# A change to a kernel

A Trainium2 kernel in raw Bass. Each change is traced through the code before it is run; then its result is given, and at the end why.

## The inputs

From the reference program:

~~~python
kernel_name = 'mk_flamingo_gated_d4_seqx_r8_09cd13'
~~~

The reference program's inputs, by name, type and shape:

~~~text
x: float32 [8, 256, 128]
ctx_1024: float32 [8, 64, 128]
mask_Bx1xSxS2_ff0: float32 [8, 1, 256, 64]
g_xattn: float32 [4]
g_ffn: float32 [4]
L0_xattn_Wq: float32 [128, 128]
L0_xattn_bq: float32 [128]
L0_xattn_Wkv: float32 [128, 256]
L0_xattn_bkv: float32 [256]
L0_xattn_Wo: float32 [128, 128]
L0_xattn_bo: float32 [128]
L0_ffn_expert_sel: float32 [16, 128]
L0_ffn_keys: float32 [16, 128, 32]
L0_ffn_values: float32 [16, 32, 128]
L0_ffn_route_scale: float32 [1]
L1_xattn_Wq: float32 [128, 128]
L1_xattn_Wk: float32 [128, 128]
L1_xattn_Wv: float32 [128, 128]
L1_xattn_gate: float32 [1, 16, 1, 1]
L1_xattn_ln_g: float32 [128]
L1_xattn_ln_b: float32 [128]
L1_xattn_Wp: float32 [128, 128]
L1_xattn_bp: float32 [128]
L1_ffn_router_w: float32 [128, 8]
L1_ffn_w1: float32 [8, 128, 352]
L1_ffn_v1: float32 [8, 128, 352]
L1_ffn_w2: float32 [8, 352, 128]
L1_ffn_bias: float32 [128]
L2_xattn_Wq: float32 [128, 128]
L2_xattn_bq: float32 [128]
L2_xattn_Wk: float32 [128, 128]
L2_xattn_bk: float32 [128]
L2_xattn_Wv: float32 [128, 128]
L2_xattn_bv: float32 [128]
L2_xattn_Wo: float32 [128, 128]
L2_xattn_bo: float32 [128]
L2_ffn_w_gate: int32 [384, 128]
L2_ffn_w_up: int32 [384, 128]
L2_ffn_w_down: int32 [128, 384]
L3_xattn_Wq: float32 [128, 512]
L3_xattn_Wk: float32 [128, 512]
L3_xattn_Wv: float32 [128, 512]
L3_xattn_Wo: float32 [512, 128]
L3_xattn_bo: float32 [128]
L3_ffn_gate_w: float32 [128, 8]
L3_ffn_gate_bias: float32 [8]
L3_ffn_w_gate: float32 [8, 128, 64]
L3_ffn_w_up: float32 [8, 128, 64]
L3_ffn_w_down: float32 [8, 64, 128]
L3_ffn_sw_gate: float32 [128, 128]
L3_ffn_sw_up: float32 [128, 128]
L3_ffn_sw_down: float32 [128, 128]
~~~

## The kernel

This version passes the check below. Parts that the changes do not touch are left out, as marked.

~~~python
from contextlib import ExitStack
import concourse.bass as bass
from concourse import mybir
F32 = mybir.dt.float32
F32R = mybir.dt.float32r
BF16 = mybir.dt.bfloat16
I32 = mybir.dt.int32
ALU = mybir.AluOpType
ACT = mybir.ActivationFunctionType
AX_X = mybir.AxisListType.X
P = 128
B, S, D, S2 = 8, 256, 128, 64
NT = B * S // P
LN_EPS = 1e-5
H, HD = 16, 8
NG, GH = 4, 4
# ... lines 17 to 23 left out
TOK = 512
NI = B * S // TOK
# ... lines 26 to 38 left out
def settled(eng, sem):
    eng.sem_inc(sem["settled"], 1)
class Program:
    def __init__(self, nc, ctx, ins, out):
        self.nc, self.ins, self.out = nc, ins, out
        self.ctx = ctx
        sb = self.sb
        self.x = sb("x", [P, NT, D], F32)
        self.const = sb("const", [P, NCONST], F32)
        self.ctx_t2 = sb("ctx_t2", [P, B, 2, S2], F32)
# ... lines 49 to 54 left out
        self.st6 = sb("st6", [P, NT, 6], F32)
        self.eps = sb("eps", [P, NT], F32)
# ... lines 57 to 62 stand in the diff
        self.nsem += 1
        return self.nc.alloc_semaphore(name=f"s{self.nsem}_{name}")
    def sems(self, *names):
        return {name: self.sem(name) for name in names}
# ... lines 67 to 69 left out
    def id(self, n=P):
# ... lines 71 to 73 left out
def setup(pr):
    nc, ins = pr.nc, pr.ins
    with nc.cleanup_on_exit(), ExitStack() as scope:
# ... lines 77 to 79 left out
        turn = pr.bank[0]
        with nc.Block() as block:
            @block.sync
            def _(sp):
                sp.dma_start(pr.const[:], ins["const"]).then_inc(const_in, 16)
                sp.dma_start(tmp[:], ins["ctx_1024"].rearrange("(a b) s d -> (b s) a d", b=2)).then_inc(ctx_in, 16)
                xv = ins["x"].rearrange("b (t p) d -> p (b t) d", p=P)
                for h in range(2):
                    sp.dma_start(pr.x[:, 8 * h:8 * h + 8], xv[:, 8 * h:8 * h + 8]).then_inc(x_in, 16)
# ... lines 89 to 94 stand in the diff
                        (w[:, 1, 0], ins["L1_xattn_Wq"]), (w[:, 1, 1], ins["L1_xattn_Wk"]),
                        (w[:, 1, 2], ins["L1_xattn_Wv"]), (w[:, 1, 3], ins["L1_xattn_Wp"]),
# ... lines 97 to 102 stand in the diff
            def _(pe):
                pe.wait_ge(const_in, 16)
# ... lines 105 to 163 left out
FIRST_2 = (
    ("p_bias",), ("p_const",), ("p_moments", 0), ("p_wx", 1), ("p_bias_c",), ("p_zero",), ("mask_in", 0), ("p_wx", 0), ("p_kc", 0), ("scale", 0),
    ("mask", 0), ("keys", 0, 0), ("p_bo",), ("turn", 0), ("p_kc", 1), ("keys", 0, 1), ("proj", 0, 0), ("p_moments", 1), ("p_kc", 2), ("p_kc", 3),
    ("scores", 0, 0, 0), ("proj", 0, 1), ("p_vc", 0), ("keys", 0, 2), ("keys", 0, 3), ("scores", 0, 1, 0), ("maxima", 0, 0), ("p_vc", 1),
    ("proj", 0, 2),
# ... lines 169 to 175 stand in the diff
    nc, ins = pr.nc, pr.ins
    gated = own_keys
    n = f"L{layer}"
    NS = 5 if own_keys else 1
    U = NG * NS
    MASK_SCALE = -1e9 / scale
    with nc.cleanup_on_exit(), ExitStack() as scope:
        def sb(name, shape, dt=F32):
            return scope.enter_context(nc.sbuf_tensor(f"{n}_{name}", shape, dt))
        wf = sb("wf", [P, 4, D]) if gated else None
        wx = sb("wx", [P, 4, NG * P], F32R)
        kc_all = sb("kc_all", [P, NG, B, S2], F32R)
        kc = sb("kc", [P, NG, GH, S2], F32R)
# ... lines 189 to 195 stand in the diff
        bo = sb("bo", [P, D])
# ... lines 197 to 199 left out
        rstd = sb("rstd", [P, NT])
        xn = sb("xn", [P, 2, D])
        xt_hi = sb("xt_hi", [P, S], F32R)
        xt_lo = sb("xt_lo", [P, S], F32R)
# ... lines 204 to 241 left out
        sem = pr.sems("bias_dma", "bias_in", "bo_in", "gate_in", "mask_dma", "settled", "wf_turned", "wf_ready", "bias_spread", "bias_turned", "bias_ready", "wx_set",
                     "wx_ready", "kc_sum", "kc_hi", "kc_split", "vc_sum", "vc_kept", "vg_weights", "vg_sum", "vg_kept", "gate_tanh", "mx_zero", "pool_set",
                     "bo_gated", "ones_set", "const_set", "stats", "moments", "var_eps",
                     "rstd", "xn_ready", "xn_turned", "xt_hi", "xt_lo", "proj_done", "proj_hi", "qk_split", "kc_ready",
                     "sc_done", "sc_taken", "m_ready", "m_turned", "m_hi", "hq_ready", "m_split", "st_done", "exp_done", "v_proj",
                     "v_ready", "v_spread", "vc_ready", "pv_done", "ot_taken", "o_turned", "rc_ready", "o_norm", "o_stats", "o_moments", "o_round",
# ... lines 248 to 252 left out
        b_proj, b_turn, b_sc, b_st, b_mt, b_o = (pr.bank[0], pr.bank[1], pr.bank[2:4], pr.bank[4:6], pr.bank[6], pr.bank[7])
# ... lines 254 to 262 left out
        def passes(eng, does):
            for step, *at in first:
                if step in does:
                    does[step](*at)
            for v in range(-2, B + 3):
                for step, db, *at in table:
                    if step in does and 0 <= v + db < B and (step, v + db, *at) not in first:
                        does[step](v + db, *at)
        with nc.Block() as block:
            @block.sync
# ... lines 273 to 282 stand in the diff
                        sp.dma_start(bias_row[0:1, :, :].rearrange("a r d -> a (r d)")[:, at:at + m],
                                     ins[name].rearrange("(a n) -> a n", a=1)).then_inc(sem["bias_in"], 16)
                        at += m
                if gated:
                    sp.dma_start(gate_row[:], ins["L1_xattn_gate"].rearrange("a h b c -> (a h b c)").partition_broadcast(P)).then_inc(sem["gate_in"], 16)
# ... lines 288 to 293 stand in the diff
                                 ins["L0_ffn_values"].rearrange("(c e) h v -> (e h) c v", e=4)).then_inc(sem["w0_in"], 16)
                if own_keys:
                    def expert(e):
                        dst = raw[:, 0]
                        es = bass.ds(e, 1)
                        sp.dma_start(dst[:, 0:352].unsqueeze(1), ins["L1_ffn_w1"][es].rearrange("e p f -> p e f")).then_inc(sem["stage_in"], 16)
                        sp.dma_start(dst[:, 352:704].unsqueeze(1), ins["L1_ffn_v1"][es].rearrange("e p f -> p e f")).then_inc(sem["stage_in"], 16)
                        sp.dma_start(dst[:, 704:960].rearrange("p (e k v) -> p e k v", e=1, k=2),
                                     ins["L1_ffn_w2"][es, 0:256].rearrange("e (k p) v -> p e k v", p=P)).then_inc(sem["stage_in"], 16)
                        sp.dma_start(dst[0:96, 960:1088].unsqueeze(1), ins["L1_ffn_w2"][es, 256:352].rearrange("e p v -> p e v")).then_inc(sem["stage_in"], 16)
# ... lines 304 to 308 left out
            def _(pool):
                def p_moments(k):
                    cols = (slice(0, 2), slice(2, NT))[k]
                    pool.wait_ge(sem["moments"], k + 1)
                    pool.tensor_tensor(ve[:, cols], mv[:, cols, 1], pr.eps[:, cols], ALU.add).then_inc(sem["var_eps"], 1)
                    pool.wait_ge(sem["var_eps"], k + 1)
                    pool.tensor_tensor(rstd[:, cols], ve[:, cols], pr.neg_half[:, cols], ALU.pow).then_inc(sem["rstd"], 1)
# ... lines 316 to 343 left out
                def keys(b, g):
# ... lines 345 to 349 left out
                def values(b):
# ... lines 351 to 353 left out
                    src = vc_all[:, bass.ds(b, 1)].rearrange("p e (a s d) -> p (e a) s d", s=2, d=HD)
# ... lines 355 to 358 left out
                def spread(b):
                    values(b)
                    if own_keys:
# ... lines 362 to 364 left out
                        dst = vs[:].rearrange("p k (a s) c -> p k a (s c)", s=2)
                        for kt in range(2):
                            for s in range(2):
                                src = v_own[:, kt].rearrange("p (a s d) -> p a s d", s=2, d=HD)[:, :, s]
# ... lines 369 to 410 left out
            def _(pe):
                def p_wf():
                    if gated:
                        for i in range(4):
                            last = pe.transpose(b_sc[0][:, i * P:(i + 1) * P], w_raw[i], pr.id())
# ... lines 416 to 422 stand in the diff
                        pe.wait_ge(sem["wx_ready"], 2)
                    need(pe, sem["kc_split"], g - 1)
                    cols = slice(g * P, (g + 1) * P)
                    bank = b_st[g % 2]
                    pe.matmul(bank[:], wx[:, 2, cols], pr.ctx_hi[:], start=True, stop=False)
                    pe.matmul(bank[:], wx[:, 2, cols], pr.ctx_lo[:], start=False, stop=False)
                    pe.matmul(bank[:], wx[:, 3, cols], pr.ctx_hi[:], start=False, stop=True).then_inc(sem["kc_sum"], 1)
# ... lines 430 to 434 left out
                            pe.wait_ge(sem["bias_in"], 16 * {0: 3, 2: 4}[layer])
# ... lines 436 to 456 left out
                    need(pe, sem["xt_lo"], b)
# ... lines 458 to 467 left out
                def proj(b, g):
                    pe.wait_ge(sem["xt_lo"], b + 1)
# ... lines 470 to 472 left out
                    cols = slice(g * P, (g + 1) * P)
# ... lines 474 to 479 left out
                def scores(b, g, i):
# ... lines 481 to 501 left out
                def maxima(b, g):
# ... lines 503 to 512 left out
                def weights(b, g, i):
# ... lines 514 to 540 left out
                def values(b):
                    if own_keys:
                        need(pe, sem["x_done"], b - 1)
                        pe.wait_ge(sem["xt_lo"], b + 1)
# ... lines 545 to 547 left out
                def pv(b, o, i):
# ... lines 549 to 574 left out
                        pe.wait_ge(sem["xt_lo"], B)
# ... lines 576 to 578 left out
                        pe.wait_ge(sem["xt_lo"], b + 3)
# ... lines 580 to 670 left out
            def _(dve):
# ... lines 672 to 675 left out
                    last.then_inc(sem["moments"], 1)
# ... lines 677 to 693 left out
                def p_wx(i):
# ... lines 695 to 699 left out
                    if gated:
                        src, hi, lo = src[:, :, 0:3], hi[:, :, 0:3], lo[:, :, 0:3]
# ... lines 702 to 729 left out
                    dve.wait_ge(sem["rstd"], 1 if b == 0 else 2)
# ... lines 731 to 737 left out
                    dve.tensor_tensor(xt_lo[:], b_turn[:, 0:S], xt_hi[:].bitcast(F32), ALU.subtract).then_inc(sem["xt_lo"], 1)
# ... lines 739 to 744 left out
                def proj(b, g):
# ... lines 746 to 751 left out
                def scores(b, g, i):
# ... lines 753 to 755 left out
                    bank = b_sc[(at + i) % 2][:]
# ... lines 757 to 769 left out
                    dst = mx[:, g % 2].rearrange("p t j c -> p (t j) c")[:, :, at_row:at_row + 2]
# ... lines 771 to 776 left out
                def maxima(b, g):
# ... lines 778 to 820 left out
def attention3(pr):
    nc, ins = pr.nc, pr.ins
    scale = HD3 ** -0.5
    NC = 4
# ... lines 825 to 837 stand in the diff
        vb = sb("vb", [P, NC, 2, HD3])
        sel3 = sb("sel3", [P, NC, P], F32R)
# ... lines 840 to 842 left out
        rstd = sb("rstd", [P, NT])
        xn = sb("xn", [P, 2, D])
        xt_hi = sb("xt_hi", [P, S], F32R)
        xt_lo = sb("xt_lo", [P, S], F32R)
# ... lines 847 to 851 left out
        pt = sb("pt", [P, NC, S])
        rs = sb("rs", [P, S])
        hr = sb("hr", [P, S])
        rb = sb("rb", [P, 2, 512])
# ... lines 856 to 862 stand in the diff
        b_q, b_turn, b_sc, b_sum, b_st, b_o = (pr.bank[0], pr.bank[1], (pr.bank[2], pr.bank[6]), pr.bank[3], pr.bank[4:6], (pr.bank[7], pr.bank[3]))
        b_mt = b_sc[0]
        tg = pr.gates[:, 3:4]
        def passes(eng, does):
            for v in range(-2, B + 3):
                for step, db, *at in STEPS_3:
                    if step in does and 0 <= v + db < B:
                        does[step](v + db, *at)
# ... lines 871 to 880 stand in the diff
                for a, name in ((1536, "L3_ffn_sw_gate"), (1664, "L3_ffn_sw_up"), (1792, "L3_ffn_sw_down")):
                    sp.dma_start(raw3[:, a:a + P], ins[name]).then_inc(sem["w3_in"], 16)
            @block.gpsimd
            def _(pool):
                pool.wait_ge(sem["moments"], 1)
                pool.tensor_tensor(ve[:], mv[:, :, 1], pr.eps[:], ALU.add).then_inc(sem["var_eps"], 1)
                pool.wait_ge(sem["var_eps"], 1)
                pool.tensor_tensor(rstd[:], ve[:], pr.neg_half[:], ALU.pow).then_inc(sem["rstd"], 1)
# ... lines 889 to 898 stand in the diff
                    pool.tensor_tensor(xb, xb, bo[:].unsqueeze(1).to_broadcast([P, 2, D]), ALU.add).then_inc(sem["x_bias"], 1)
                def keys(b, h):
                    need(pool, sem["st_done"], b * 2 + (h - 1))
                    pairs = slice(2 * h, 2 * h + 2)
# ... lines 903 to 906 left out
                def split(b):
                    if isinstance(b, int) and b == 0:
                        pool.wait_ge(sem["w3_in"], 96)
                        pool.tensor_copy(pr.big_hi[:, 1152:1152 + 1920], raw3[:]).then_inc(sem["w3_hi"], 1)
                        pool.wait_ge(sem["w3_hi"], 1)
# ... lines 912 to 917 stand in the diff
                                                  pr.c("half")[:, s:s + 1].unsqueeze(2).to_broadcast([P, NC, HD3]), ALU.mult)
                    last.then_inc(sem["vb_ready"], 1)
                    split(b)
# ... lines 921 to 935 stand in the diff
                    pe.wait_ge(sem["xn_ready"], b + 1)
                    need(pe, sem["xt_lo"], b)
# ... lines 938 to 941 left out
                def proj(b, h):
                    pe.wait_ge(sem["xt_lo"], b + 1)
                    need(pe, sem["q_taken"], b * 2 + h)
                    for e in range(2):
                        cols = slice((2 * h + e) * P, (2 * h + e + 1) * P)
                        o = b_q[:, e * S:(e + 1) * S]
                        pe.matmul(o, wq_hi[:, cols], xt_hi[:], start=True, stop=False)
# ... lines 949 to 954 stand in the diff
                    if t == 0:
# ... lines 956 to 962 left out
                def maxima(b):
# ... lines 964 to 967 left out
                def weights(b, h):
# ... lines 969 to 976 left out
                def sums(b):
# ... lines 978 to 982 left out
                def pv(b, h):
# ... lines 984 to 993 left out
                def divide(b, h):
# ... lines 995 to 998 left out
                def y(b):
                    pe.wait_ge(sem["o_taken"], b * 2 + 2)
# ... lines 1001 to 1028 stand in the diff
                    act.copy(q[:, 2 * h:2 * h + 2].rearrange("p c s -> p (c s)"), b_q[:]).then_inc(sem["q_taken"], 1)
                def maxima(b):
                    act.wait_ge(sem["m_turned"], b + 1)
                    need(act, sem["m_split"], b)
                    act.activation(hm[:].bitcast(F32R), b_mt[:, 0:S], ACT.Copy, scale=pr.c("a16")).then_inc(sem["m_hi"], 1)
                def weights(b, h):
                    need(act, sem["o_done"], b * 2 + (h - 1))
                    act.wait_ge(sem["st_done"], b * 2 + h + 1)
                    act.activation(pt[:, 2 * h:2 * h + 2].rearrange("p c s -> p (c s)"), b_st[h][:], ACT.Exp, scale=scale).then_inc(sem["exp_done"], 1)
                def parts(b):
                    act.wait_ge(sem["r_ready"], b + 1)
                    need(act, sem["r_split"], b)
                    act.activation(hr[:].bitcast(F32R), rs[:], ACT.Copy, scale=pr.c("a16")).then_inc(sem["r_hi"], 1)
                def divide(b, h):
# ... lines 1043 to 1061 stand in the diff
                    need(dve, sem["xn_turned"], b)
                    for t in range(2):
                        tile = bass.ds(b * 2 + t, 1)
                        last = dve.tensor_scalar(xn[:, t:t + 1], pr.x[:, tile], mv[:, tile, 0], rstd[:, tile], ALU.subtract, ALU.mult)
                    last.then_inc(sem["xn_ready"], 1)
                def turn(b):
                    dve.wait_ge(sem["xt_hi"], b + 1)
                    need(dve, sem["q_done"], b * 2)
                    dve.tensor_tensor(xt_lo[:], b_turn[:, 0:S], xt_hi[:].bitcast(F32), ALU.subtract).then_inc(sem["xt_lo"], 1)
                def scores(b, t):
# ... lines 1072 to 1080 left out
                def maxima(b):
# ... lines 1082 to 1084 left out
                def sums(b):
# ... lines 1086 to 1088 left out
                def parts(b):
# ... lines 1090 to 1092 left out
                def divide(b, h):
# ... lines 1094 to 1104 left out
def ffn(pr, layer):
    nc, ins = pr.nc, pr.ins
# ... lines 1107 to 1109 left out
    E = {0: E0, 1: E1, 2: 0, 3: E3}[layer]
# ... lines 1111 to 1114 left out
    T = TOK // P
# ... lines 1116 to 1142 left out
    with nc.cleanup_on_exit(), ExitStack() as scope:
        def sb(name, shape, dt=F32):
            return scope.enter_context(nc.sbuf_tensor(f"{n}_{name}", shape, dt))
        mv = sb("mv", [P, NT, 2])
        ve = sb("ve", [P, NT])
        rstd = sb("rstd", [P, NT])
        xn = sb("xn", [P, T, D])
        xt_hi = sb("xt_hi", [P, NI, TOK], F32R)
        xt_lo = sb("xt_lo", [P, NI, TOK], F32R)
# ... lines 1152 to 1176 left out
        if layer == 0:
            sel_rows = sb("sel_rows", [E0, D])
# ... lines 1179 to 1185 stand in the diff
            gtop = sb("gtop", [P, T, 8])
            gwant = sb("gwant", [P, T, 8])
            gleft = sb("gleft", [P, T, NG3 + 8 - 2])
        sem = pr.sems("mask_dma", "loaded", "prep_pe", "prep_act", "prep_dve", "settled", "stats", "moments", "var_eps", "rstd", "xn_ready", "xn_turned",
# ... lines 1190 to 1195 left out
        b_y, b_turn = pr.bank[5], pr.bank[7]
        tg = pr.gates[:, 4 + layer:5 + layer]
        hi, lo = pr.big_hi, pr.big_lo
# ... lines 1199 to 1202 left out
        PREP_DVE = {0: 5, 1: 4, 2: 6, 3: 6}[layer]
        PREP_ACT = {0: 0, 1: 0, 2: 3, 3: 0}[layer]
        LOADED = 16 * {0: 2, 1: 2, 2: 3, 3: 2}[layer]
# ... lines 1206 to 1236 left out
        def passes(eng, does):
            def run(steps):
                for step, *at in steps:
                    if step in does:
                        does[step](*at)
            first = front(0)
            run([("moments", 0)] + first[0] + [("moments", 1)] + first[1] + [("moments", 2)])
            for stage in first[2:]:
                run(stage)
            run([("moments", 3)])
            run(order(0))
            for i in range(1, NI):
                run(order(i))
            run(flush)
        with nc.Block() as block:
            @block.sync
            def _(sp):
                if layer == 0:
                    loads = ((sel_rows[:], ins["L0_ffn_expert_sel"]), (extra[:, 0:1], ins["L0_ffn_route_scale"].partition_broadcast(P)))
# ... lines 1256 to 1264 stand in the diff
                    sp.dma_start(dst, src).then_inc(sem["loaded"], 16)
                if layer == 1:
                    for h in range(2):
                        sp.dma_start(pr.mask2[:, :, h], ins["mask_Bx1xSxS2_ff0"].rearrange("b a (t p) s -> p (b a t) s", p=P)).then_inc(sem["mask_dma"], 16)
                    sp.wait_ge(sem["mask_dma"], 32)
            @block.gpsimd
            def _(pool):
                def moments(i):
                    cols = slice(i * T, i * T + T)
                    pool.wait_ge(sem["moments"], i + 1)
                    pool.tensor_tensor(ve[:, cols], mv[:, cols, 1], pr.eps[:, cols], ALU.add).then_inc(sem["var_eps"], 1)
                    pool.wait_ge(sem["var_eps"], i + 1)
                    pool.tensor_tensor(rstd[:, cols], ve[:, cols], pr.neg_half[:, cols], ALU.pow).then_inc(sem["rstd"], 1)
# ... lines 1278 to 1286 left out
                    pool.tensor_tensor(h[0:m, r], h[0:m, r], gb[0:m, gate_slot(c)], ALU.mult).then_inc(sem["h_done"], 1)
# ... lines 1288 to 1294 stand in the diff
                    for m in range(3):
                        pe.wait_ge(sem["prep_dve"], m + 1)
# ... lines 1297 to 1303 stand in the diff
                        need(pe, sem["gts_ready"], i)
                    else:
                        need(pe, sem["x_done"], i)
                        need(pe, sem["xt_lo"], i)
# ... lines 1308 to 1312 left out
                    pe.wait_ge(sem["xt_lo"], i + 1)
# ... lines 1314 to 1322 left out
                def up(i, c):
                    m = rows(c)
                    first, second, _down = weights_at(c)
# ... lines 1326 to 1331 stand in the diff
                        pe.matmul(bank[0:m], hi[:, at:at + m], xl, start=False, stop=False)
                        last = pe.matmul(bank[0:m], lo[:, at:at + m], xh, start=False, stop=True)
# ... lines 1334 to 1357 left out
                        pe.wait_ge(sem["xt_lo"], i + 2)
# ... lines 1359 to 1367 left out
            def _(act):
                if layer == 2:
                    for m in range(3):
                        act.wait_ge(sem["prep_pe"], m + 1)
                        act.copy(hi[:, m * 384:(m + 1) * 384], pr.bank[m][:, 0:384]).then_inc(sem["prep_act"], 1)
                if layer == 1:
                    act.wait_ge(sem["loaded"], LOADED)
# ... lines 1375 to 1380 left out
                def logits(i):
                    scores = b_turn[:, 0:T * E].rearrange("p (t e) -> p t e", e=E)
# ... lines 1383 to 1419 left out
            def _(dve):
                count = [0]
                def prep(ins_):
                    count[0] += 1
                    ins_.then_inc(sem["prep_dve"], 1)
                    dve.wait_ge(sem["prep_dve"], count[0])
                def moments(i):
                    for tile in range(i * T, i * T + T):
                        last = dve.bn_stats(pr.st6[:, tile], pr.x[:, tile])
                    last.then_inc(sem["stats"], 1)
                    dve.wait_ge(sem["stats"], i + 1)
                    settled(dve, sem)
                    for tile in range(i * T, i * T + T):
                        last = dve.bn_aggr(mv[:, tile], pr.st6[:, tile])
# ... lines 1434 to 1446 stand in the diff
                    prep(dve.memset(want[:], SENTINEL))
                    prep(dve.tensor_copy(sel[:], pr.c({0: "self0", 1: "e8", 3: "self3"}[layer])))
                    dve.wait_ge(sem["loaded"], LOADED)
                if layer == 0:
                    dve.wait_ge(sem["prep_pe"], 1)
                    prep(dve.tensor_copy(router[:], b_turn[:, 0:E0]))
# ... lines 1453 to 1460 stand in the diff
                    dve.wait_ge(sem["rstd"], i + 1)
                    for t in range(T):
# ... lines 1463 to 1468 stand in the diff
                    dve.tensor_tensor(xt_lo[:, at].rearrange("p a t -> p (a t)"), b_turn[:],
                                      xt_hi[:, at].rearrange("p a t -> p (a t)").bitcast(F32), ALU.subtract).then_inc(sem["xt_lo"], 1)
                def logits(i):
# ... lines 1472 to 1489 left out
                    if layer == 1:
                        scores = b_turn[:, 0:T * E].rearrange("p (t e) -> p t e", e=E)
# ... lines 1492 to 1561 left out
def ffn_wide(pr, layer):
    nc, ins = pr.nc, pr.ins
    n_ = f"L{layer}f"
    C = {0: 4, 3: 5}[layer]
    E = {0: E0, 3: E3}[layer]
# ... lines 1567 to 1571 left out
    T = TOK // P
# ... lines 1573 to 1586 left out
    with nc.cleanup_on_exit(), ExitStack() as scope:
        def sb(name, shape, dt=F32):
            return scope.enter_context(nc.sbuf_tensor(f"{n_}_{name}", shape, dt))
        mv = sb("mv", [P, NT, 2])
        ve = sb("ve", [P, NT])
        rstd = sb("rstd", [P, NT])
        xn = sb("xn", [P, 2, T, D])
        xt_hi = sb("xt_hi", [P, NI, TOK], F32R)
        xt_lo = sb("xt_lo", [P, NI, TOK], F32R)
# ... lines 1596 to 1625 left out
        sem = pr.sems("loaded", "prep_pe", "prep_dve", "settled", "stats", "moments", "var_eps", "rstd", "xn_ready", "gx_zero", "xn_turned",
                      "xt_raw", "xt_hi", "xt_lo", "logits_done", "logits_exp", "routed", "gates_turned", "gates_hi",
                      "gts_ready", "up_done", "gate_done", "act_done", "half_done", "h_done", "gate_copied", "hi_done", "lo_dve", "lo_pool",
                      "down_done", "yt_ready", "y_turned", "x_done")
# ... lines 1630 to 1637 left out
        b_turn = pr.bank[7]
        tg = pr.gates[:, 4 + layer:5 + layer]
        hi, lo = pr.big_hi, pr.big_lo
        NROUTE = {0: 20, 3: 30}[layer]
        PREP_DVE = {0: 4, 3: 5}[layer]
# ... lines 1643 to 1666 left out
        def passes(eng, does):
            def run(steps):
                for step, at in steps:
                    if step in does:
                        does[step](at)
            run(first)
            for n in range(N):
                run(order(n))
            run(flush)
        with nc.Block() as block:
# ... lines 1677 to 1683 left out
                    sp.dma_start(dst, src).then_inc(sem["loaded"], 16)
# ... lines 1685 to 1688 left out
                    pool.wait_ge(sem["moments"], i + 1)
                    pool.tensor_tensor(ve[:, cols], mv[:, cols, 1], pr.eps[:, cols], ALU.add).then_inc(sem["var_eps"], 1)
                    pool.wait_ge(sem["var_eps"], i + 1)
                    pool.tensor_tensor(rstd[:, cols], ve[:, cols], pr.neg_half[:, cols], ALU.pow).then_inc(sem["rstd"], 1)
# ... lines 1693 to 1712 left out
                pe.wait_ge(sem["loaded"], 32)
                if layer == 0:
                    pe.transpose(b_y[:, 0:E0], sel_rows[:], pr.id(E0)).then_inc(sem["prep_pe"], 1)
# ... lines 1716 to 1718 left out
                        pe.wait_ge(sem["xt_lo"], 1)
# ... lines 1720 to 1724 left out
                        pe.wait_ge(sem["prep_dve"], PREP_DVE)
# ... lines 1726 to 1734 left out
                        pe.wait_ge(sem["xt_lo"], NI)
# ... lines 1736 to 1744 left out
                    pe.wait_ge(sem["xt_lo"], i + 1)
# ... lines 1746 to 1817 left out
            def _(dve):
                count = [0]
                def prep(ins_):
                    count[0] += 1
                    ins_.then_inc(sem["prep_dve"], 1)
                    dve.wait_ge(sem["prep_dve"], count[0])
# ... lines 1824 to 1826 left out
                    last.then_inc(sem["stats"], 1)
                    dve.wait_ge(sem["stats"], i + 1)
# ... lines 1829 to 1831 left out
                    last.then_inc(sem["moments"], 1)
# ... lines 1833 to 1836 left out
                    dve.wait_ge(sem["loaded"], 32)
                    if layer == 0:
                        dve.wait_ge(sem["prep_pe"], 1)
# ... lines 1840 to 1844 left out
                def scale(i):
                    dve.wait_ge(sem["rstd"], i + 1)
# ... lines 1847 to 1853 left out
                    dve.tensor_tensor(xt_lo[:, i], b_front[i][:], xt_hi[:, i].bitcast(F32), ALU.subtract).then_inc(sem["xt_lo"], 1)
# ... lines 1855 to 1945 left out
def store(pr):
    stored = pr.sem("stored")
    with pr.nc.Block() as block:
        @block.sync
        def _(sp):
            ov = pr.out.rearrange("b (t p) d -> p (b t) d", p=P)
            for h in range(2):
                sp.dma_start(ov[:, 8 * h:8 * h + 8], pr.x[:, 8 * h:8 * h + 8]).then_inc(stored, 16)
            sp.wait_ge(stored, 32)
def build(nc, ins, out):
    with ExitStack() as ctx:
        pr = Program(nc, ctx, ins, out)
        setup(pr)
        attention(pr, 0, own_keys=False, masked=False, biased=True, scale=HD ** -0.5)
        ffn_wide(pr, 0)
# ... lines 1961 to 1969 stand in the diff
    import numpy as np
# ... lines 1971 to 1976 left out
    cols = {
# ... lines 1978 to 1995 left out
_INS = ["x", "ctx_1024", "mask_Bx1xSxS2_ff0", "g_xattn", "g_ffn",
# ... lines 1997 to 2005 left out
def kernel(**inputs):
# ... lines 2007 to 2011 left out
    arrays, ins = {}, {}
    values = {name: _np.ascontiguousarray(inputs[name]) for name in _INS}
    values["const"] = constants()
    for name, a in values.items():
        arrays[f"in_{name}_dram"] = a
        ins[name] = nc.dram_tensor(f"in_{name}_dram", a.shape, _mybir.dt.from_np(a.dtype), kind="ExternalInput").ap()
# ... lines 2018 to 2021 left out
~~~

## The check

Each version is built for the chip and then run in the instruction-level simulator with its race detector on. The run must end, and the outputs must be finite and agree with the reference within bounds. A version can fail by a data race, a semaphore race, a deadlock, NaN or inf, wrong values, a read of memory that it has not written, or a refusal by the build. The simulator fills memory that was never written with NaN and refuses most reads of bytes that still belong to an earlier tile.

## Change 1, to the kernel above

~~~diff
--- before.py
+++ after.py
@@ -57,6 +57,9 @@
         self.neg_half = sb("neg_half", [P, NT], F32)
         self.bank = [ctx.enter_context(nc.psum_tensor(f"bank{i}", [P, 512], F32)) for i in range(8)]
         self.nsem = 0
+        self.bias_t = {layer: sb(f"bias_t{layer}", [2 * NG, P], F32) for layer in (0, 2)}
+        self.bias_in = {layer: self.sem(f"bias_in{layer}") for layer in (0, 2)}
+        self.wi_in, self.w3_in = self.sem("wi_in"), self.sem("w3_in")
     def sb(self, name, shape, dt):
         return self.ctx.enter_context(self.nc.sbuf_tensor(name, shape, dt))
     def sem(self, name):
@@ -89,6 +92,13 @@
                 sp.dma_start(pr.gates[:, 0:4], ins["g_xattn"].partition_broadcast(P)).then_inc(g_in, 16)
                 sp.dma_start(pr.gates[:, 4:8], ins["g_ffn"].partition_broadcast(P)).then_inc(g_in, 16)
                 w = pr.w_att
+                def load_bias(layer):
+                    names = {0: ("L0_xattn_bq", "L0_xattn_bkv"), 2: ("L2_xattn_bq", "L2_xattn_bk")}[layer]
+                    for i, name in enumerate(names):
+                        for t in range(4):
+                            sp.dma_start(pr.bias_t[layer][NG * i:NG * i + NG].rearrange("g (h t d) -> g h t d", h=GH, t=4)[:, :, t],
+                                         ins[name][0:D].rearrange("(g h d) -> g h d", g=NG, h=GH)).then_inc(pr.bias_in[layer], 16)
+                load_bias(0)
                 for dst, src in (
                         (w[:, 0, 0], ins["L0_xattn_Wq"]), (w[:, 0, 1:3], ins["L0_xattn_Wkv"].rearrange("p (a n) -> p a n", a=2)),
                         (w[:, 0, 3], ins["L0_xattn_Wo"]),
@@ -97,6 +107,7 @@
                         (w[:, 2, 0], ins["L2_xattn_Wq"]), (w[:, 2, 1], ins["L2_xattn_Wk"]),
                         (w[:, 2, 2], ins["L2_xattn_Wv"]), (w[:, 2, 3], ins["L2_xattn_Wo"])):
                     sp.dma_start(dst, src).then_inc(w_in, 16)
+                load_bias(2)
                 sp.wait_ge(x_in, 32)
                 sp.wait_ge(w_in, 11 * 16)
             @block.tensor
@@ -169,7 +180,7 @@
 )
 STEPS_3 = (
     ("divide", -1, 0), ("pv", -1, 1), ("turn", 1), ("scale", 2), ("divide", -1, 1), ("weights", 0, 0), ("proj", 1, 0), ("weights", 0, 1),
-    ("values", 1), ("proj", 1, 1), ("pv", 0, 0), ("sums", 0), ("scores", 1, 0), ("scores", 1, 1), ("parts", 0), ("y", -1), ("keys", 2, 0),
+    ("context_values", 1), ("values", 1), ("proj", 1, 1), ("pv", 0, 0), ("sums", 0), ("scores", 1, 0), ("scores", 1, 1), ("parts", 0), ("y", -1), ("keys", 2, 0),
     ("keys", 2, 1), ("maxima", 1),
 )
 def attention(pr, layer, own_keys, masked, biased, scale, extra=None):
@@ -189,7 +200,7 @@
         vc_all = sb("vc_all", [P, B, D])
         vc = sb("vc", [P, H // 2, 32])
         bias_row = sb("bias_row", [1, 4, D]) if biased else None
-        bias_t = sb("bias_t", [2 * NG, P]) if biased else None
+        bias_t = pr.bias_t[layer] if biased else None
         bias_c = sb("bias_c", [P, 2, NG])
         bias_ca = sb("bias_ca", [P, 2, NG])
         ones1 = sb("ones1", [1, P])
@@ -273,10 +284,6 @@
             def _(sp):
                 if biased:
                     names = {0: ("L0_xattn_bq", "L0_xattn_bkv", "L0_xattn_bo"), 2: ("L2_xattn_bq", "L2_xattn_bk", "L2_xattn_bv", "L2_xattn_bo")}[layer]
-                    for i, (name, row) in enumerate({0: (("L0_xattn_bq", 0), ("L0_xattn_bkv", 0)), 2: (("L2_xattn_bq", 0), ("L2_xattn_bk", 0))}[layer]):
-                        for t in range(4):
-                            sp.dma_start(bias_t[NG * i:NG * i + NG].rearrange("g (h t d) -> g h t d", h=GH, t=4)[:, :, t],
-                                         ins[name][0:D].rearrange("(g h d) -> g h d", g=NG, h=GH)).then_inc(sem["bias_dma"], 16)
                     at = 0
                     for name in names:
                         m = ins[name].shape[0]
@@ -288,6 +295,15 @@
                     sp.dma_start(ln_gb[:, 0:1], ins["L1_xattn_ln_g"].rearrange("(p a) -> p a", a=1)).then_inc(sem["gate_in"], 16)
                     sp.dma_start(ln_gb[:, 1:2], ins["L1_xattn_ln_b"].rearrange("(p a) -> p a", a=1)).then_inc(sem["gate_in"], 16)
                 sp.dma_start(bo[:], ins[{0: "L0_xattn_bo", 1: "L1_xattn_bp", 2: "L2_xattn_bo"}[layer]].partition_broadcast(P)).then_inc(sem["bo_in"], 16)
+                if layer == 2:
+                    for dst, src in ((pr.wi[:, 0:3], ins["L2_ffn_w_gate"].rearrange("(c p) d -> p c d", p=P)),
+                                     (pr.wi[:, 3:6], ins["L2_ffn_w_up"].rearrange("(c p) d -> p c d", p=P)),
+                                     (pr.wi[:, 6:9], ins["L2_ffn_w_down"].rearrange("d (c p) -> d c p", p=P))):
+                        sp.dma_start(dst, src).then_inc(pr.wi_in, 16)
+                    for dst, src in ((pr.w3[:, 1], ins["L3_xattn_Wk"]), (pr.w3[:, 0], ins["L3_xattn_Wq"]), (pr.w3[:, 2], ins["L3_xattn_Wv"]),
+                                     (pr.w3[:, 3].rearrange("p (c n) -> p c n", n=D), ins["L3_xattn_Wo"].rearrange("(c p) n -> p c n", p=P)),
+                                     (pr.bo3[:], ins["L3_xattn_bo"].partition_broadcast(P))):
+                        sp.dma_start(dst, src).then_inc(pr.w3_in, 16)
                 if layer == 0:
                     sp.dma_start(raw0[:, 0].rearrange("p (e h) -> p e h", e=E0), ins["L0_ffn_keys"].rearrange("e p h -> p e h")).then_inc(sem["w0_in"], 16)
                     sp.dma_start(raw0[:, 1].rearrange("p (c v) -> p c v", c=4),
@@ -416,7 +432,7 @@
                         last.then_inc(sem["wf_turned"], 1)
                 def p_bias():
                     if biased:
-                        pe.wait_ge(sem["bias_dma"], 16 * 8)
+                        pe.wait_ge(pr.bias_in[layer], 16 * 8)
                         pe.transpose(b_sc[1][:, 0:2 * NG], bias_t[:], pr.id(2 * NG)).then_inc(sem["bias_turned"], 1)
                 def p_kc(g):
                     if g == 0:
@@ -825,13 +841,11 @@
     with nc.cleanup_on_exit(), ExitStack() as scope:
         def sb(name, shape, dt=F32):
             return scope.enter_context(nc.sbuf_tensor(f"L3_{name}", shape, dt))
-        wq = sb("wq", [P, 512])
-        wk = sb("wk", [P, 512])
-        wv = sb("wv", [P, 512])
-        wo = sb("wo", [P, NC, D])
+        wq, wk, wv = (pr.w3[:, i] for i in range(3))
+        wo = pr.w3[:, 3].rearrange("p (c n) -> p c n", n=D)
         wq_hi = sb("wq_hi", [P, 512], F32R)
         wq_lo = sb("wq_lo", [P, 512], F32R)
-        bo = sb("bo", [P, D])
+        bo = pr.bo3
         kt_all = sb("kt_all", [P, NC, B, S2])
         v_all = sb("v_all", [P, B, 512])
         kb = sb("kb", [P, NC, 2, S2])
@@ -856,7 +870,7 @@
         rt = sb("rt", [P, S], F32R)
         self_ = sb("self", [P, NC, P], F32R)
         on = sb("on", [P, NC, S])
-        sem = pr.sems("loaded", "w3_in", "prep_pe", "prep_act", "prep_dve", "settled", "prep_pool", "stats", "moments", "var_eps", "rstd",
+        sem = pr.sems("w3_in", "v_done", "v_taken", "prep_pe", "prep_act", "prep_dve", "settled", "prep_pool", "stats", "moments", "var_eps", "rstd",
                      "xn_ready", "xn_turned", "xt_hi", "xt_lo", "q_done", "q_taken", "kb_ready", "sc_done", "sc_taken", "m_ready",
                      "m_turned", "m_hi", "hq_ready", "m_split", "st_done", "exp_done", "sum_done", "r_ready", "r_hi", "r_split", "r_cast", "r_copied", "o_done", "o_taken", "y_done",
                      "x_bias", "x_done", "w3_hi", "vb_ready")
@@ -871,10 +885,6 @@
         with nc.Block() as block:
             @block.sync
             def _(sp):
-                for dst, src in ((wq[:], ins["L3_xattn_Wq"]), (wk[:], ins["L3_xattn_Wk"]), (wv[:], ins["L3_xattn_Wv"]),
-                                 (wo[:], ins["L3_xattn_Wo"].rearrange("(c p) n -> p c n", p=P)),
-                                 (bo[:], ins["L3_xattn_bo"].partition_broadcast(P))):
-                    sp.dma_start(dst, src).then_inc(sem["loaded"], 16)
                 for a, name in ((0, "L3_ffn_w_gate"), (512, "L3_ffn_w_up")):
                     sp.dma_start(raw3[:, a:a + 512].rearrange("p (e i) -> p e i", e=E3), ins[name].rearrange("e p i -> p e i")).then_inc(sem["w3_in"], 16)
                 sp.dma_start(raw3[:, 1024:1536].rearrange("p (c v) -> p c v", c=4), ins["L3_ffn_w_down"].rearrange("(c e) i v -> (e i) c v", e=2)).then_inc(sem["w3_in"], 16)
@@ -889,10 +899,10 @@
                 pool.memset(kb[:], 0.0).then_inc(sem["prep_pool"], 1)
                 pool.memset(vb[:], 0.0).then_inc(sem["prep_pool"], 1)
                 pool.memset(mx[:], 0.0).then_inc(sem["prep_pool"], 1)
-                pool.wait_ge(sem["loaded"], 80)
+                pool.wait_ge(pr.w3_in, 80)
                 pool.tensor_scalar(bo[:], bo[:], tg, None, ALU.mult).then_inc(sem["prep_pool"], 1)
                 pool.wait_ge(sem["prep_pool"], 4)
-                pool.wait_ge(sem["prep_act"], 12)
+                pool.wait_ge(sem["prep_act"], 4)
                 def turn(b):
                     pool.wait_ge(sem["xn_ready"], b + 1)
                     xb = pr.x[:, tiles(b, 2)]
@@ -912,6 +922,7 @@
                         pool.tensor_tensor(pr.big_lo[:, 1152:1152 + 1920], raw3[:], pr.big_hi[:, 1152:1152 + 1920].bitcast(F32), ALU.subtract)
                 def values(b):
                     need(pool, sem["o_done"], b * 2)
+                    pool.wait_ge(sem["v_taken"], b + 1)
                     src = v_all[:, bass.ds(b, 1)].rearrange("p e (c s d) -> p (e c) s d", c=NC, s=2)
                     for s in range(2):
                         last = pool.tensor_tensor(vb[:, :, s], src[:, :, s],
@@ -921,15 +932,10 @@
                 passes(pool, {"turn": turn, "keys": keys, "values": values})
             @block.tensor
             def _(pe):
-                pe.wait_ge(sem["loaded"], 80)
+                pe.wait_ge(pr.w3_in, 80)
                 for c in range(NC):
                     pe.matmul(pr.bank[c][:], wk[:, c * P:(c + 1) * P], pr.ctx_t2[:, :, 0], start=True, stop=True).then_inc(sem["prep_pe"], 1)
-                for e in range(B):
-                    bank = pr.bank[(NC + e) % 8]
-                    if e >= 4:
-                        pe.wait_ge(sem["prep_act"], e - 4 + 1)
-                    pe.matmul(bank[:], pr.ctx_t2[:, e].rearrange("p a s -> p (a s)"), wv[:], start=True, stop=True).then_inc(sem["prep_pe"], 1)
-                pe.wait_ge(sem["prep_act"], 12)
+                pe.wait_ge(sem["prep_act"], 4)
                 pe.wait_ge(sem["prep_dve"], 4)
                 pe.wait_ge(sem["prep_pool"], 4)
                 def turn(b):
@@ -949,6 +955,9 @@
                         pe.matmul(o, wq_hi[:, cols], xt_lo[:], start=False, stop=False)
                         last = pe.matmul(o, wq_lo[:, cols], xt_hi[:], start=False, stop=True)
                     last.then_inc(sem["q_done"], 1)
+                def context_values(b):
+                    pe.wait_ge(sem["xt_lo"], b + 1)
+                    pe.matmul(b_turn[:], pr.ctx_t2[:, b].rearrange("p a s -> p (a s)"), wv[:], start=True, stop=True).then_inc(sem["v_done"], 1)
                 def scores(b, t):
                     pe.wait_ge(sem["q_taken"], b * 2 + 2)
                     pe.wait_ge(sem["kb_ready"], b * 2 + 2)
@@ -1001,28 +1010,28 @@
                     if isinstance(b, int) and b == B - 1:
                         pe.wait_ge(sem["x_done"], B - 1)
                     elif isinstance(b, int) and b == B - 2:
-                        pe.wait_ge(sem["xt_lo"], B)
+                        pe.wait_ge(sem["v_taken"], B)
                         pe.wait_ge(sem["x_done"], B - 2)
                     else:
-                        pe.wait_ge(sem["xt_lo"], b + 3)
+                        pe.wait_ge(sem["v_taken"], b + 3)
                     for t in range(2):
                         for c in range(NC):
                             last = pe.matmul(b_turn[:, t * P:(t + 1) * P], on[:, c, t * P:(t + 1) * P], wo[:, c], start=(c == 0), stop=(c == NC - 1))
                     last.then_inc(sem["y_done"], 1)
-                passes(pe, {"turn": turn, "proj": proj, "scores": scores, "maxima": maxima, "weights": weights,
+                passes(pe, {"turn": turn, "context_values": context_values, "proj": proj, "scores": scores, "maxima": maxima, "weights": weights,
                             "sums": sums, "pv": pv, "divide": divide, "y": y})
             @block.scalar
             def _(act):
                 for c in range(NC):
                     act.wait_ge(sem["prep_pe"], c + 1)
                     act.copy(kt_all[:, c].rearrange("p b s -> p (b s)"), pr.bank[c][:]).then_inc(sem["prep_act"], 1)
-                for e in range(B):
-                    act.wait_ge(sem["prep_pe"], NC + e + 1)
-                    act.copy(v_all[:, e], pr.bank[(NC + e) % 8][:]).then_inc(sem["prep_act"], 1)
                 def turn(b):
                     act.wait_ge(sem["xn_turned"], b + 1)
                     need(act, sem["q_done"], b * 2)
                     act.copy(xt_hi[:], b_turn[:, 0:S]).then_inc(sem["xt_hi"], 1)
+                def context_values(b):
+                    act.wait_ge(sem["v_done"], b + 1)
+                    act.copy(v_all[:, b], b_turn[:]).then_inc(sem["v_taken"], 1)
                 def proj(b, h):
                     need(act, sem["st_done"], b * 2 + (h - 1))
                     act.wait_ge(sem["q_done"], b * 2 + h + 1)
@@ -1043,19 +1052,18 @@
                     act.wait_ge(sem["r_cast"], b * 2 + h + 1)
                     need(act, sem["o_taken"], b * 2 + (h - 1))
                     act.copy(rb[:, h], b_st[h][:]).then_inc(sem["r_copied"], 1)
-                passes(act, {"turn": turn, "proj": proj, "maxima": maxima, "weights": weights, "parts": parts, "divide": divide})
+                passes(act, {"turn": turn, "context_values": context_values, "proj": proj, "maxima": maxima, "weights": weights, "parts": parts, "divide": divide})
             @block.vector
             def _(dve):
                 for tile in range(NT):
                     last = dve.bn_aggr(mv[:, tile], pr.st6[:, tile])
                 last.then_inc(sem["moments"], 1)
-                dve.wait_ge(sem["loaded"], 80)
+                dve.wait_ge(pr.w3_in, 80)
                 dve.tensor_copy(wq_hi[:], wq[:]).then_inc(sem["prep_dve"], 1)
                 dve.wait_ge(sem["prep_dve"], 1)
                 dve.tensor_tensor(wq_lo[:], wq[:], wq_hi[:].bitcast(F32), ALU.subtract).then_inc(sem["prep_dve"], 1)
                 dve.tensor_scalar(sel3[:].rearrange("p c n -> p (c n)"), pr.c("self3"), -1.0, None, ALU.mult).then_inc(sem["prep_dve"], 1)
                 dve.tensor_copy(self_[:].rearrange("p c n -> p (c n)"), pr.c("self3")).then_inc(sem["prep_dve"], 1)
-                dve.wait_ge(sem["prep_act"], 12)
                 dve.wait_ge(sem["prep_pool"], 3)
                 dve.wait_ge(sem["rstd"], 1)
                 def scale_x(b):
@@ -1179,7 +1187,7 @@
         if layer == 1:
             bias_col = sb("bias_col", [P, 1])
         if layer == 2:
-            wi = sb("wi", [P, 9, P], I32)
+            wi = pr.wi
             wf = sb("wf", [P, 9, P])
         if layer == 3:
             gs = sb("gs", [P, T, NG3 + 8 - 2])
@@ -1256,9 +1264,7 @@
                 elif layer == 1:
                     loads = ((router[:], ins["L1_ffn_router_w"]), (bias_col[:], ins["L1_ffn_bias"].rearrange("(p a) -> p a", a=1)))
                 elif layer == 2:
-                    loads = ((wi[:, 0:3], ins["L2_ffn_w_gate"].rearrange("(c p) d -> p c d", p=P)),
-                             (wi[:, 3:6], ins["L2_ffn_w_up"].rearrange("(c p) d -> p c d", p=P)),
-                             (wi[:, 6:9], ins["L2_ffn_w_down"].rearrange("d (c p) -> d c p", p=P)))
+                    loads = ()
                 else:
                     loads = ((router[:], ins["L3_ffn_gate_w"]), (extra[:], ins["L3_ffn_gate_bias"].partition_broadcast(P)))
                 for dst, src in loads:
@@ -1288,7 +1294,8 @@
                 passes(pool, {"moments": moments, "mul": mul} if POOL_GATES else {"moments": moments})
             @block.tensor
             def _(pe):
-                pe.wait_ge(sem["loaded"], LOADED)
+                if layer != 2:
+                    pe.wait_ge(sem["loaded"], LOADED)
                 if layer == 0:
                     pe.transpose(b_turn[:, 0:E0], sel_rows[:], pr.id(E0)).then_inc(sem["prep_pe"], 1)
                 if layer == 2:
@@ -1297,7 +1304,8 @@
                         for k in range(3):
                             last = pe.transpose(pr.bank[m][:, k * P:(k + 1) * P], wf[:, 3 * m + k], pr.id())
                         last.then_inc(sem["prep_pe"], 1)
-                pe.wait_ge(sem["prep_dve"], PREP_DVE)
+                if layer != 2:
+                    pe.wait_ge(sem["prep_dve"], PREP_DVE)
                 def turn(i):
                     pe.wait_ge(sem["xn_ready"], i + 1)
                     if E:
@@ -1326,6 +1334,8 @@
                     xh = xt_hi[:, bass.ds(i, 1)].rearrange("p a t -> p (a t)")
                     xl = xt_lo[:, bass.ds(i, 1)].rearrange("p a t -> p (a t)")
                     pe.wait_ge(sem["xt_lo"], i + 1)
+                    if layer == 2 and i == 0 and c == 0:
+                        pe.wait_ge(sem["prep_dve"], PREP_DVE)
                     need(pe, sem["half_done"], i * C + (c - distance(c) + 1))
                     for at, bank in ((first, b_g[c % NS]),) + (((second, b_u[c % NS]),) if HAS_UP else ()):
                         pe.matmul(bank[0:m], hi[:, at:at + m], xh, start=True, stop=False)
@@ -1434,13 +1444,9 @@
                     last.then_inc(sem["moments"], 1)
                 moments(0)
                 if layer == 2:
-                    dve.wait_ge(sem["loaded"], LOADED)
+                    dve.wait_ge(pr.wi_in, 48)
                     for m in range(3):
                         prep(dve.tensor_scalar(wf[:, 3 * m:3 * m + 3], wi[:, 3 * m:3 * m + 3], 1.0 / 127.0, None, ALU.mult))
-                    for m in range(3):
-                        cols = slice(m * 384, (m + 1) * 384)
-                        dve.wait_ge(sem["prep_act"], m + 1)
-                        prep(dve.tensor_tensor(lo[:, cols], pr.bank[m][:, 0:384], hi[:, cols].bitcast(F32), ALU.subtract))
                 if E:
                     prep(dve.memset(gx[:], 0.0))
                     prep(dve.memset(cand[:], SENTINEL))
@@ -1453,8 +1459,6 @@
                 if layer == 3:
                     prep(dve.memset(gs[:], SENTINEL))
                     prep(dve.memset(gwant[:], SENTINEL))
-                PREPARED = count[0]
-                assert PREPARED == PREP_DVE, PREPARED
                 dve.sem_inc(sem["x_done"], 1)
                 def scale(i):
                     need(dve, sem["xn_turned"], i)
@@ -1463,6 +1467,13 @@
                         tile = bass.ds(i * T + t, 1)
                         last = dve.tensor_scalar(xn[:, t:t + 1], pr.x[:, tile], mv[:, tile, 0], rstd[:, tile], ALU.subtract, ALU.mult)
                     last.then_inc(sem["xn_ready"], 1)
+                    if layer == 2 and i == 0:
+                        low_weights()
+                def low_weights():
+                    for m in range(3):
+                        cols = slice(m * 384, (m + 1) * 384)
+                        dve.wait_ge(sem["prep_act"], m + 1)
+                        prep(dve.tensor_tensor(lo[:, cols], pr.bank[m][:, 0:384], hi[:, cols].bitcast(F32), ALU.subtract))
                 def turn(i):
                     dve.wait_ge(sem["xt_hi"], i + 1)
                     at = bass.ds(i, 1)
@@ -1961,9 +1972,11 @@
         attention(pr, 1, own_keys=True, masked=False, biased=False, scale=HD ** -0.5)
         with nc.sbuf_tensor("mask2", [P, NT, 2, S2], F32) as pr.mask2:
             ffn(pr, 1)
-            attention(pr, 2, own_keys=False, masked=True, biased=True, scale=D ** -0.5)
-        ffn(pr, 2)
-        attention3(pr)
+            with nc.sbuf_tensor("wi", [P, 9, P], I32) as pr.wi, nc.sbuf_tensor("w3", [P, 4, 512], F32) as pr.w3, \
+                    nc.sbuf_tensor("bo3", [P, D], F32) as pr.bo3:
+                attention(pr, 2, own_keys=False, masked=True, biased=True, scale=D ** -0.5)
+                ffn(pr, 2)
+                attention3(pr)
         ffn_wide(pr, 3)
         store(pr)
 def constants():
~~~

### Trace

1. Hunks in order.
 - `Program.__init__`: persistent `bias_t[0|2]` ([8,128] F32), semaphores `bias_in[0|2]`, `wi_in`, `w3_in`.
 - `setup`: SP loads `pr.bias_t` for layers 0 and 2.
 - `STEPS_3`: new step `("context_values", 1)` before `values`.
 - `attention`: `bias_t` aliased, old bias DMAs removed; in layer 2, SP loads `pr.wi`, `pr.w3`, `pr.bo3`; `p_bias` waits on `pr.bias_in[layer]`.
 - `attention3`: `wq/wk/wv/wo/bo` become views; `loaded` goes, `v_done`/`v_taken` come; 8 preparatory value matmuls and copies go; thresholds 12 become 4; PE/ACT `context_values(b)` use `b_turn` (bank 1); `y` waits on `v_taken`; Pool `values` waits on `v_taken`.
 - `ffn`: `wi = pr.wi`, `loads = ()` for layer 2; PE start waits become conditional; `up(0,0)` waits on `prep_dve`; the `lo` preparation moves after `scale(0)`; the count assertion goes.
 - `build`: `wi`, `w3`, `bo3` span attention 2, ffn 2 and attention3; `mask2` now lives as long.

2. Bias. `load_bias` issues 2 names x 4 values of `t` = 8 DMAs of +16, so 128 per layer. PE waits `16 * 8` = 128, the full total, so no intermediate value is used. The destinations cover rows 0..3 and 4..7 and t = 0..3, all of [8,128]. Does leaving `setup` disturb loads in flight? `bias_t` and `bias_in` are made in `__init__`, outside the `cleanup_on_exit` scope of `setup`, and `pr.sem` is called after `self.nsem = 0`. The storage is not handed on. Closed by `pe.wait_ge(pr.bias_in[layer], 16 * 8)`. The internals of `cleanup_on_exit` are not printed.

3. Early weights. `wi_in`: 3 DMAs = 48, matching `dve.wait_ge(pr.wi_in, 48)`. `w3_in`: 5 DMAs = 80, and PE, DVE and Pool each wait 80 before touching a view. The local `sem["w3_in"]` is a different object with its own 96 and the number prefix keeps the names apart. The view order is `w3[:,0]` = Wq, 1 = Wk, 2 = Wv, 3 = Wo, matching `(pr.w3[:, i] for i in range(3))`. `wi` is I32 and only DVE reads it. ACT reads neither `w3` nor `bo3`. Pool scales `bo` in place after its wait and is its reader.

4. Space. Attention 2 gains 4608 + 8192 + 512 = 13312 bytes less one 512-byte `bias_t`. Attention3 formerly held 8192 + 512 itself; it now gains `mask2` (16*2*64*4 = 8192) and `wi` (4608). Ffn 2 gains 16896. The total cannot be formed, since many allocations are left out. Visible ones such as `v_all` 16 KiB, `xt_hi`/`xt_lo` 8 KiB each and `raw3` 7.5 KiB are modest against about 208 KiB.

5. Attention3 preparation. PE writes banks 0..3, ACT copies them to `kt_all`, `prep_act` reaches 4. PE and Pool wait for 4. DVE lost its wait for 12: does it touch banks 0..3 early? Its first PSUM access is in `turn` after `xt_hi`; its later score reads follow PE matmuls that come after PE's own wait for 4. Closed.

6. `b_turn` in attention3, start. At v=-1: PE `turn(0)`, ACT copies to `xt_hi`, DVE subtracts, `xt_lo` = 1. PE `context_values(0)` waits `xt_lo >= 1`, so both readers have finished, then writes all 512 columns with start=True. ACT waits `v_done >= 1` and copies to `v_all[:,0]`. `y(-2)` does not run. At v=0 PE `turn(1)` overwrites `b_turn` with no printed `v_taken` wait. Can it beat ACT's copy? Between them PE runs `scores(0, 0)`, which waits `q_taken >= 0*2+2` = 2. That increment belongs to ACT `proj(0,1)`, which ACT issues after `context_values(0)`. The Trainium skill's TensorE page says ACT is strict FIFO, and the increment fires at completion, so the copy has finished. The same chain covers v=0 to v=1, with `q_taken >= 4`.

7. Middle trip, v=3. PE: `turn(4)`, `context_values(4)` waiting `xt_lo >= 5`, then `y(2)` waiting `v_taken >= 5`. `v_taken` = 5 is exactly ACT's copy for b=4. So `y` does not overwrite values being read. Does `context_values(4)` overwrite `y(1)` unread? `turn(4)` stands between and writes the same columns; its guard against `x_done` is partly in left-out lines 938 to 941 and is not altered by the diff. `context_values` comes after `turn(4)` and adds no earlier write there.

8. Last trips. v=6: `context_values(7)`, `y(5)` waits `v_taken >= 8`. v=7: no `context_values(8)`; `y(6)` waits `v_taken >= 8` = B, and `x_done`. v=8: `y(7)` waits `x_done >= 7`. All are reachable: the count tops out at 8.

9. Waiting cycle? Every engine walks the same `STEPS_3`. PE's `context_values(v+1)` stands after `weights(v,1)` and before `proj(v+1,1)`; ACT has the same position; Pool `values(v+1)` comes later and waits `v_taken >= v+2`. `y(v-1)` is later than both. No new wait points to a later table entry. Pool `values(b)` reads `v_all[:,b]` after `v_taken >= b+1`: written before read. The vb reuse guard `o_done` remains.

10. Operand legality: one matmul of K=128, M=128, N=512 in F32 fills one 2 KiB bank. ACT reads PSUM and writes SBUF. Pool touches no PSUM. `wk[:, c*P:...]` and `wo[:, c]` index 2-D and 3-D views with the old shapes.

11. Ffn 2. DVE: `moments(0)`, wait 48, three conversions, `prep_dve` = 3. PE waits m+1 and transposes into banks 0..2; ACT copies to `hi`, `prep_act` = 3. DVE then signals `xn_ready` in `scale(0)` and runs `low_weights`, raising `prep_dve` to 6. PE passes `turn(0)` into bank 7, disjoint from banks 0..2. ACT does its weight copies before its passes, so `low_weights` waits on nothing behind itself. DVE reaches `turn(0)` after it, which feeds `xt_lo`.

12. Could PE overwrite banks 0..2 or read `lo` before DVE is done? `up(0,0)` waits `prep_dve >= PREP_DVE` = 6 before its matmuls. 3 + 3 = 6, and E = 0 adds none. `hi` is covered through the same chain. Later chunks follow on PE. `y` writes use `b_y` = bank 5, after `up`.

13. Is `loaded` still awaited in layer 2? PE skips it, DVE's is replaced, ACT's printed one is under `layer == 1`, and the other DVE one is with `if E`. Lines 1375 to 1380 and any other use of `PREPARED` are left out; no printed line uses either for layer 2. The early `x_done` increment stands before `scale` as before.

14. Weighing. No step led to a fault. The riskiest new access is the ACT read of `b_turn` for `v_all`, against PE's next `turn`; it closes with `pe.wait_ge(sem["q_taken"], b * 2 + 2)` at the start and `pe.wait_ge(sem["v_taken"], b + 3)` later. Residual risks are space, and DMAs in flight over a scope exit. The forecast is a pass.

Verdict before the run: it passes the check (chance of passing: 83 in 100).

### Result

The version passed the check. It also gave the right result on a Trainium2 chip.

## Why change 1 passed

A near version read memory that it had not written, or went out of bounds:

~~~text
RuntimeError: Attempt to read data for sbuf tensor mask2 (id: 124) accessed memory that's potentially conflicting with
  - wi (line 1975, 
~~~

From that version to this one:

~~~diff
--- before.py
+++ after.py
@@ -1973,8 +1973,9 @@
         with nc.sbuf_tensor("mask2", [P, NT, 2, S2], F32) as pr.mask2:
             ffn(pr, 1)
-        with nc.sbuf_tensor("wi", [P, 9, P], I32) as pr.wi, nc.sbuf_tensor("w3", [P, 4, 512], F32) as pr.w3, nc.sbuf_tensor("bo3", [P, D], F32) as pr.bo3:
-            attention(pr, 2, own_keys=False, masked=True, biased=True, scale=D ** -0.5)
-            ffn(pr, 2)
-            attention3(pr)
+            with nc.sbuf_tensor("wi", [P, 9, P], I32) as pr.wi, nc.sbuf_tensor("w3", [P, 4, 512], F32) as pr.w3, \
+                    nc.sbuf_tensor("bo3", [P, D], F32) as pr.bo3:
+                attention(pr, 2, own_keys=False, masked=True, biased=True, scale=D ** -0.5)
+                ffn(pr, 2)
+                attention3(pr)
         ffn_wide(pr, 3)
         store(pr)
~~~

The version passes because `mask2` stays allocated until its last reader is done. SP fills it in `ffn(pr, 1)` with `sp.dma_start(pr.mask2[:, :, h], ...)` and waits `sp.wait_ge(sem["mask_dma"], 32)`. Its reader is `attention(pr, 2, ..., masked=True, ...)`. The reading line itself is left out, but the message confirms a read.

The near version closed the `mask2` block after `ffn(pr, 1)` and then opened `nc.sbuf_tensor("wi", [P, 9, P], I32)`. The allocator could give `wi` the released bytes, and the simulator refused the read: sbuf tensor `mask2`, "potentially conflicting with - wi". The passing version indents the `with` for `wi`, `w3` and `bo3` inside the `mask2` block, so the four tensors are live together and cannot share bytes.

The deciding rule, from the message and the code's scopes, is that a tensor read by a later phase must still be held when new tensors are allocated that could take its bytes and be written before that read. In the original kernel `attention(pr, 2, ...)` stood inside the `mask2` block. That the DMA into `pr.wi` would spoil the mask on a chip is likely, but not run.

The trace in hindsight. The forecast was right. No step decided the near version's risk: step 1 notes that `mask2` "now lives as long" and step 4 only counts its 8192 bytes; none asks who reads it after `ffn(pr, 1)`.

Step 4 is false: "less one 512-byte `bias_t`" and "Ffn 2 gains 16896" omit the two persistent `bias_t` tensors, 1024 bytes per partition. Attention 2 gains 13824, ffn 2 gains 17920, and attention3 gains 13824, not just 12800.

The pass settles the open space doubt and the doubt over bias loads crossing the `setup` exit. Steps 4, 7 and 13 rested partly on left-out lines, and step 2 on internals that are not printed.

To carry over. When a change moves allocations to a longer or earlier scope, list for each tensor around them its last reader, and check that this reader still stands inside the tensor's `with` block.
